# A change to a kernel

A Trainium2 kernel in raw Bass. Each change is traced through the code before it is run; then its result is given, and at the end why.

## The kernel

This version passes the check below. Parts that the changes do not touch are left out, as marked.

~~~python
from contextlib import ExitStack
import numpy as np
import concourse.bass as bass
from concourse import mybir
F32 = mybir.dt.float32
F32R = mybir.dt.float32r
BF16 = mybir.dt.bfloat16
U32 = mybir.dt.uint32
ALU = mybir.AluOpType
ACT = mybir.ActivationFunctionType
AX_X = mybir.AxisListType.X
P = 128
EPS = 1e-5
SENTINEL = -1.0e30
BLOCKED = "blocked"
TAKEN = -3.0e30
DMA_NS = 2500
LATE_NS = 0
HANDOVER_NS = 100
class Plan:
    def __init__(self):
        self.end = {}
    def after(self, marks):
        return max([self.end[(sem.name, value)] for sem, value in marks], default=0)
class Engine:
    def __init__(self, engine, sem, plan, usual_ns):
        self.engine, self.sem, self.count, self.seen = engine, sem, 0, {}
        self.plan, self.usual_ns, self.clock = plan, usual_ns, 0
    def wait(self, marks):
        for sem, value in marks:
            if self.seen.get(sem.name, 0) < value:
                self.seen[sem.name] = value
                self.engine.wait_ge(sem, value)
    def do(self, fn, after=(), reuse=(), ns=None):
        self.wait(after)
        self.wait(reuse)
        self.count += 1
        fn(self.engine).then_inc(self.sem, 1)
        self.clock = max(self.clock, self.plan.after(after), self.plan.after(reuse)) + (ns or self.usual_ns)
        self.plan.end[(self.sem.name, self.count)] = self.clock + HANDOVER_NS
        return (self.sem, self.count)
    def dma(self, fn, counter, after=(), reuse=()):
        self.wait(after)
        self.wait(reuse)
        counter.count += 16
        fn(self.engine).then_inc(counter.sem, 16)
        start = max(self.clock, self.plan.after(after), self.plan.after(reuse))
        self.clock = start + self.usual_ns
        self.plan.end[(counter.sem.name, counter.count)] = start + DMA_NS
        return (counter.sem, counter.count)
class Counter:
    def __init__(self, sem):
        self.sem, self.count = sem, 0
class Ring:
    def __init__(self, buffers):
        self.buffers, self.free = buffers, [()] * len(buffers)
        self.idle = list(range(len(buffers)))
    def take(self):
        i = self.idle.pop(0)
        return i, self.buffers[i], self.free[i]
    def give(self, i, marks):
        assert i not in self.idle
        self.free[i] = tuple(marks)
        self.idle.append(i)
def build(nc, x_in, ctx_in, ctxT_in, wqT_in, wkvT_in, woT_in, bq_in, bkv_in, bo_in, pw_in, uT_in,
          w1T_in, w2T_in, b2_in, rT_in, wg_in, wu_in, wd_in, wsgu_in, wsd_in, out_pad):
    NB, S, D = x_in.shape
    T = NB * S
    TILES = S // P
    DT = D // P
    H, HD = 16, D // 16
    PAIRS = H // 2
    HP = PAIRS // 2
    ROWS = P // 2
    L = w1T_in.shape[1]
    KR = 3
    NE = rT_in.shape[2]
    CAP = 128
    FH = wg_in.shape[2]
    FC = FH // 2
    ROW = D + NE + 1
    SLOTS = NE * CAP
    slots_dram = nc.dram_tensor("expert_slots", (SLOTS, ROW), F32, kind="Internal").ap()
    ctx = ExitStack()
    with ctx:
        def sb(name, shape, dt=F32):
            return ctx.enter_context(nc.sbuf_tensor(name, list(shape), dt))
        def ps(name):
            return ctx.enter_context(nc.psum_tensor(name, [P, 512], F32))
        def sem(name):
            return ctx.enter_context(nc.semaphore(name))
        plan = Plan()
        pe = Engine(nc.tensor, sem("pe_done"), plan, 100)
        dve = Engine(nc.vector, sem("dve_done"), plan, 200)
        act = Engine(nc.scalar, sem("act_done"), plan, 480)
        pool = Engine(nc.gpsimd, sem("pool_done"), plan, 1200)
        sp = Engine(nc.sync, sem("sp_done"), plan, 60)
        identr = sb("identr", (P, P), F32R)
        before = sb("before", (P, P), BF16)
# ... lines 100 to 119 left out
        X = Ring([sb(f"x{i}", (P, TILES, D)) for i in range(4)])
        xhat = Ring([sb(f"xhat{i}", (P, TILES, D)) for i in range(4)])
# ... lines 122 to 126 left out
        k1_raw = sb("k1_raw", (P, HP, S))
# ... lines 128 to 130 left out
        exps = sb("exps", (P, 3, TILES, 2, S))
        E = Ring([exps[:, i] for i in range(3)])
# ... lines 133 to 149 left out
        c3T = pw[0:L, :]
        row = Ring([sb(f"row{i}", (P, TILES, ROW)) for i in range(1)])
        router_mem = sb("router_mem", (P, 2, DT, S))
        xdT = router_mem[:, 0]
        lmax = sb("lmax", (P, TILES))
        prob = sb("prob", (P, TILES, NE))
        psum_ = sb("psum_", (P, TILES))
        ptop = sb("ptop", (P, TILES, 8))
        prep = sb("prep", (P, TILES, NE))
        pmask = sb("pmask", (P, TILES, NE))
        pmask_bf = sb("pmask_bf", (P, TILES, NE), BF16)
        tsum = sb("tsum", (P, TILES))
        seen_cnt = [sb(f"seen_cnt{i}", (P, NE)) for i in range(2)]
        pos = prob
        sval = prep
        stop8 = sb("stop8", (P, TILES, 8))
        sidx = Ring([sb(f"sidx{i}", (P, TILES, 8), U32) for i in range(2)])
        sT_a = router_mem[0:FC, 1]
        stage = [k1_raw[:, :, :].rearrange("p n s -> p (n s)"),
                 router_mem[:, :, :, :].rearrange("p a b s -> p (a b s)")]
        empty_rows = row.buffers[0][:, 0, :]
        NW = 2
        WE = 2 * DT * FH + 2 * D
        ew_mem = exps[:, :, :, :, :].rearrange("p i t k s -> p (i t k s)")[:, 0:NW * WE].rearrange(
            "p (i n) -> p i n", i=NW)
        ew_mem = [ew_mem[:, i, :] for i in range(NW)]
        ewg = [w[:, 0:DT * FH].rearrange("p (a f) -> p a f", a=DT) for w in ew_mem]
        ewu = [w[:, DT * FH:2 * DT * FH].rearrange("p (a f) -> p a f", a=DT) for w in ew_mem]
        ewd = [w[0:FC, 2 * DT * FH:WE].rearrange("p (a d) -> p a d", a=2) for w in ew_mem]
        NX = 2
        erow = [row.buffers[0][:, 0, :], row.buffers[0][:, 1, :]]
        eid = [sidx.buffers[0][:, 0, 0:1], sidx.buffers[0][:, 0, 1:2], sidx.buffers[0][:, 0, 2:3]]
        exT = [xhat.buffers[i][:, t, :] for i in range(2) for t in range(2)]
        ey = [X.buffers[i][:, 0, :] for i in range(3)]
        work = Ring([ps(f"work{i}") for i in range(4)])
        score = Ring([ps(f"score{i}") for i in range(2)])
        HB, HQ = 32, 4
        attn_out = [ps(f"attn_out{i}") for i in range(2)]
        def outT(g):
            return attn_out[g // 2][:, (g % 2) * S:(g % 2 + 1) * S]
        attn_out_free = [()] * TILES
        c_w = Counter(sem("weights_in"))
        c_stage = [Counter(sem(f"stage_in{i}")) for i in range(2)]
        c_x = [Counter(sem(f"x_in{i}")) for i in range(4)]
        c_ctxT = Counter(sem("ctxT_in"))
        c_ctx = Counter(sem("ctx_in"))
        c_k1 = Counter(sem("k1_in"))
        c_m = [Counter(sem(f"max_rows{i}")) for i in range(2)]
        c_init = Counter(sem("slots_init"))
        c_out = [Counter(sem(f"out_store{i}")) for i in range(2)]
        c_scat = [Counter(sem(f"dispatch{i}")) for i in range(2)]
        c_ew = [Counter(sem(f"expert_w{i}")) for i in range(NW)]
        c_er = [Counter(sem(f"expert_rows{i}")) for i in range(NX)]
        c_add = Counter(sem("combine"))
        ident0 = xhat.buffers[0][:, 0, 0:P]
        m_id0 = pool.do(lambda e: e.memset(ident0, 0.0))
        m_id = pool.do(lambda e: e.affine_select(out=ident0, in_=ident0, compare_op=ALU.not_equal,
                                                 fill=1.0, base=0, pattern=[[-1, P]], channel_multiplier=1),
                       after=[m_id0])
        m_id = m_idr = act.do(lambda e: e.copy(identr[:, :], ident0), after=[m_id])
        xhat.free[0] = (m_idr,)
        ident = identr[:, :].bitcast(F32)
        m_b0 = pool.do(lambda e: e.memset(before[:, :], 1.0))
        m_before = pool.do(lambda e: e.affine_select(out=before[:, :], in_=before[:, :], compare_op=ALU.is_ge,
                                                     fill=0.0, base=-1, pattern=[[1, P]],
                                                     channel_multiplier=-1), after=[m_b0])
        m_ones = pool.do(lambda e: e.memset(ones_bf[:, :], 1.0))
        m_mh = pool.do(lambda e: e.memset(minus_half[:, :], -0.5))
        m_tok0 = pool.do(lambda e: e.iota(token_no[:, :], [[0, 1]], base=0, channel_multiplier=1,
                                          allow_small_or_imprecise_dtypes=True))
        m_er0 = pool.do(lambda e: e.memset(empty_rows, 0.0))
        m_er = pool.do(lambda e: e.tensor_scalar(empty_rows[:, ROW - 1:ROW], token_no[:, :], float(T), None,
                                                 ALU.add), after=[m_er0, m_tok0])
        m_end = pool.do(lambda e: e.iota(expert_end[:, :], [[-CAP, NE]], base=SLOTS, channel_multiplier=0,
                                         allow_small_or_imprecise_dtypes=True))
        m_lr = pool.do(lambda e: e.memset(low_rows[:, :], 0.0), after=[m_end])
        for base in (0, ROWS):
            m_lr = pool.do(lambda e, b=base: e.memset(low_rows[b + 32:b + 64, :], -1.0), after=[m_lr])
            m_lr = pool.do(lambda e, b=base: e.affine_select(
                out=low_rows[b + 32:b + 64, :], in_=low_rows[b + 32:b + 64, :], compare_op=ALU.is_ge, fill=0.0,
                base=-16, pattern=[[0, 1]], channel_multiplier=1), after=[m_lr])
        m_or = pool.do(lambda e: e.memset(one_rows[:, :], 0.0), after=[m_lr])
        for base in (0, ROWS):
            m_or = pool.do(lambda e, b=base: e.memset(one_rows[b + 32:b + 64, :], 1.0), after=[m_or])
            m_or = pool.do(lambda e, b=base: e.affine_select(
                out=one_rows[b + 32:b + 64, :], in_=one_rows[b + 32:b + 64, :], compare_op=ALU.is_gt, fill=0.0,
                base=16, pattern=[[0, 1]], channel_multiplier=-1), after=[m_or])
        m_qz = []
        for t in stack.buffers:
            m_qz.append(dve.do(lambda e, t=t: e.memset(t[:, :, :].bitcast(F32), 0.0)))
        m_qz.append(pool.do(lambda e: e.memset(q_st[:, :, :, :].bitcast(F32), 0.0), after=[m_or]))
        for t in v_x:
            m_qz.append(dve.do(lambda e, t=t: e.memset(t[:, :, :, HD:HD + 1], 1.0)))
        m_qz.append(dve.do(lambda e: e.memset(zb[:, :, :, L:], SENTINEL)))
        m_qz.append(dve.do(lambda e: e.memset(top3[:, :, :, KR:], SENTINEL)))
        m_ao = [dve.do(lambda e, t=t: e.memset(t[:, :], 0.0)) for t in attn_out]
        m_cnt0 = dve.do(lambda e: e.memset(seen_cnt[0][:, :], 0.0))
        m_init = sp.dma(lambda e: e.dma_start(slots_dram.rearrange("(e c) f -> c e f", c=CAP),
                                              empty_rows.unsqueeze(1).broadcast_to([P, NE, ROW])),
                        c_init, after=[m_er])
        m_init = sp.dma(lambda e: e.dma_start(out_pad[T:T + CAP, :], empty_rows[:, 0:D]), c_init, after=[m_er])
        row.free[0] = (m_init,)
        def bcast(v, n):
            return v.rearrange("(a d) -> a d", a=1).broadcast_to([P, n])
        for dst, src in ((bq[:, :], bcast(bq_in, D)), (bkv[:, :], bcast(bkv_in, 2 * D)), (bo[:, :], bcast(bo_in, D)),
                         (b2[:, :], b2_in), (pw[:, :], pw_in), (uT[:, :], uT_in), (rT[:, :, :], rT_in),
                         (wsgu[:, :, :], wsgu_in), (wsd[:, :, :], wsd_in)):
            m_w = sp.dma(lambda e, d=dst, s=src: e.dma_start(d, s), c_w)
        _, wk, free = work.take()
        for dt in range(DT):
            m = pe.do(lambda e, wk=wk, dt=dt: e.matmul(wk[:, dt * 64:dt * 64 + 3 * L], pw[:, dt * P:(dt + 1) * P],
                                                      uT[:, :], start=True, stop=True), after=[m_w])
        gsrc = wk[:, 0:DT * 64].rearrange("p (t n) -> p t n", t=DT)[:, :, 0:3 * L]
        m1 = act.do(lambda e: e.copy(gT[0][:, :, :], gsrc), after=[m])
        m_g = dve.do(lambda e: e.tensor_tensor(gT[1][:, :, :], gsrc, gT[0][:, :, :].bitcast(F32), ALU.subtract),
                     after=[m, m1])
# ... lines 266 to 268 left out
        def load_parts(dst, src, n):
            nonlocal n_st
            i = n_st % 2
            n_st += 1
            buf = stage[i][:, 0:n]
            m = sp.dma(lambda e: e.dma_start(buf, src), c_stage[i], reuse=stage_free[i])
            mh = act.do(lambda e: e.copy(dst[0], buf), after=[m])
            ml = dve.do(lambda e: e.tensor_tensor(dst[1], buf, dst[0].bitcast(F32), ALU.subtract), after=[m, mh])
            stage_free[i] = (mh, ml)
            return ml
        def flat(t):
            return t.rearrange("p a b -> p (a b)")
        m_wq = load_parts([flat(w[:, :, :]) for w in wq], flat(wqT_in), DT * D)
        m_wkv = load_parts([flat(w[:, :, :]) for w in wkv], flat(wkvT_in), DT * 2 * D)
        m_wo = load_parts([flat(w[:, :, :]) for w in wo], flat(woT_in), DT * D)
        m_wmix = []
        mix_jobs = []
        for n, src in ((0, w1T_in), (1, w2T_in)):
            for l in range(0, L, 2):
                mix_jobs.append((n, l, src))
        def load_mix():
            nonlocal m_k1one
            for n, l, src in mix_jobs:
                m = load_parts([w[:, l:l + 2, :, :].rearrange("p l a b -> p (l a b)") for w in wmix[n]],
                               src[:, l:l + 2, :, :].rearrange("p l a b -> p (l a b)"), 2 * DT * D)
                m_wmix.append(m)
                yield stage_free[n_st % 2]
            m_k1one = dve.do(lambda e: e.memset(k1_raw[:, :, :], 1.0), reuse=stage_free[0])
            dstate["xdT"] = dstate["sT"] = stage_free[1]
        m_k1one = None
        def layer_norm(src, src_marks, dst, dst_free):
            im, mvb, fm = mv.take()
            iv, ve, fv = veps.take()
            ir, rs, fr = rstd.take()
            last = None
            for t in range(TILES):
                i, st, f = stats.take()
                m = dve.do(lambda e, st=st, t=t: e.bn_stats(st[:, :], src[:, t, :]), after=[src_marks[t]], ns=335)
                m = dve.do(lambda e, st=st, t=t: e.bn_aggr(mvb[:, t, :], st[:, :]), after=[m], reuse=fm, ns=75)
                stats.give(i, [m])
            m = dve.do(lambda e: e.tensor_scalar(ve[:, :], mvb[:, :, 1], EPS, None, ALU.add), after=[m], reuse=fv)
            m = pool.do(lambda e: e.tensor_tensor(rs[:, :], ve[:, :], minus_half[:, :], ALU.pow),
                        after=[m, m_mh], reuse=fr, ns=630)
            veps.give(iv, [m])
            out = []
            for t in range(TILES):
                out.append(dve.do(lambda e, t=t: e.tensor_scalar(dst[:, t, 0:D], src[:, t, :], mvb[:, t, 0:1],
                                                                rs[:, t:t + 1], ALU.subtract, ALU.mult),
                                  after=[m], reuse=dst_free, ns=323))
            mv.give(im, out)
            rstd.give(ir, out)
            return out
        def transposed(src, marks, both=False):
            i, wk, free = work.take()
            v = wk[:, :].rearrange("p (a b) -> p a b", a=DT)
            for t in range(TILES):
                for dt in range(DT):
                    m = pe.do(lambda e, t=t, dt=dt: e.transpose(v[:, dt, t * P:(t + 1) * P],
                                                                src[:, t, dt * P:(dt + 1) * P], ident),
                              after=[*(marks if both else [marks[t]]), m_id], reuse=free, ns=107)
            return i, v, m
        def claim(ring):
            while not ring.idle:
                yield BLOCKED
            return ring.take()
        def transposed_parts(src, marks, both=False):
            ip, (hi, lo), free = yield from claim(parts)
            i, v, m = transposed(src, marks, both)
            mh = act.do(lambda e: e.copy(hi[:, :, :], v[:, :, :]), after=[m], reuse=free)
            ml = dve.do(lambda e: e.tensor_tensor(lo[:, :, :], v[:, :, :], hi[:, :, :].bitcast(F32), ALU.subtract),
                        after=[m, mh], reuse=free, ns=602)
            work.give(i, [mh, ml])
            return ip, (hi, lo), ml, m
        TERMS = ((0, 0), (1, 0), (0, 1))
        def product3(out, left, right, after, reuse, ns=107):
            n = 0
            for a, b in TERMS:
                for dt in range(DT):
                    lhs, rhs = left(a, dt), right(b, dt)
                    m = pe.do(lambda e: e.matmul(out, lhs, rhs, start=(n == 0), stop=(n == 3 * DT - 1)),
                              after=after, reuse=reuse, ns=ns)
                    n += 1
            return m
# ... lines 352 to 565 left out
        def prepare():
            last = [None, None]
            for job in jobs:
                layer = job["layer"]
                while last[layer] and len(last[layer]["halves"]) < 2:
                    yield BLOCKED
                if last[layer]:
                    v_free[layer] = tuple(av for _, av in last[layer]["halves"])
                yield from (prepare_0 if layer == 0 else prepare_1)(job)
                last[layer] = job
                yield ()
        def raw_keys():
            while m_k1one is None:
                yield BLOCKED
            for layer, b in order:
                if layer == 1:
                    src = ctxT_in[b].rearrange("(n k r) s -> k r n s", k=2, r=HD)
                    for half in range(2):
                        i, raw, free = yield from claim(k1)
                        for k in range(2):
                            for r0 in (0, 16, 48):
                                m = sp.dma(lambda e, k=k, r0=r0, half=half: e.dma_start(
                                    raw[ROWS * k + r0:ROWS * k + r0 + 16, :, :],
                                    src[k][:, half * HP:(half + 1) * HP, :]), c_k1, after=[m_k1one], reuse=free)
                        k_raw.append((i, raw, m))
                        yield ()
        def attend_half(half):
            hs = hstate[half]
            hd = slice(half * P, (half + 1) * P)
            taken = 0
            for n, job in enumerate(jobs):
                while "q" not in job:
                    yield BLOCKED
                vx, v_marks = job["v"]
                k_marks, q_marks = [], []
                rd = []
                if job["layer"] == 0:
                    ikt, kt, mk = job["k"]
                    for t in range(TILES):
                        d, r = yield from stack_half(kt[:, t, hd], [mk[t]], t, half, False, k_st, hs["st"])
                        k_marks += d
                        rd += r
                    job.setdefault("k_read", []).append(rd)
                    if len(job["k_read"]) == 2:
                        xhat.give(ikt, [m for r in job["k_read"] for m in r])
                else:
                    pr = slice(half * HP, (half + 1) * HP)
                    while len(k_raw) <= 2 * job["b"] + half:
                        yield BLOCKED
                    ik, raw, mr = k_raw[2 * job["b"] + half]
                    yield [mr]
                    m1 = act.do(lambda e: e.copy(k_st[:, pr, :], raw[:, :, :]), after=[mr], reuse=hs["st"], ns=950)
                    m2 = dve.do(lambda e: e.scalar_tensor_tensor(k_st[:, pr, :], k_st[:, pr, :].bitcast(F32),
                                                                 low_rows[:, :], raw[:, :, :], ALU.mult, ALU.add),
                                after=[m1, m_lr], ns=1150)
                    k1.give(ik, [m2])
                    k_marks = [m2]
                ih, xh, mq = job["q"]
                rd = []
                for t in range(TILES):
                    d, r = yield from stack_half(xh[:, t, hd], [mq[t]], t, half, True, q_st, hs["st"])
                    q_marks += d
                    rd += r
                job.setdefault("q_read", []).append(rd)
                if len(job["q_read"]) == 2:
                    xhat.give(ih, [m for r in job["q_read"] for m in r])
                yield q_marks
                job["halves"].append((yield from attend(n, half, vx, q_marks, k_marks, v_marks)))
                yield ()
        def complete():
            nonlocal completed
            for n, job in enumerate(jobs):
                while len(job["halves"]) < 2:
                    yield BLOCKED
                ix, xb, mb = job["x"]
                out = [w for w, _ in job["halves"]]
                yield out
                if job["layer"] == 0:
                    ip, (hi, lo), mp, rdm = yield from transposed_parts(ctx_o, out, both=True)
                    ctx_o_free[:] = [rdm]
                    completed = n
                    yield [mp]
                    marks = []
                    for t in range(TILES):
                        i, wk, free = work.take()
                        tk = slice(t * P, (t + 1) * P)
                        m = product3(wk[:, 0:D], lambda a, dt, tk=tk: (hi, lo)[a][:, dt, tk],
                                     lambda a, dt: wo[a][:, dt, :], after=[mp, m_wo], reuse=free)
                        r = dve.do(lambda e, wk=wk, t=t: e.tensor_tensor(xb[:, t, :], xb[:, t, :], wk[:, 0:D],
                                                                         ALU.add), after=[m, mb], ns=335)
                        work.give(i, [r])
                        marks.append(r)
                    parts.give(ip, [m])
                    xs[job["b"]] = (ix, xb, marks)
                    emitted["A"] = job["b"]
                else:
                    mo = pool.do(lambda e: e.tensor_tensor(xb[:, :, :], xb[:, :, :], ctx_o[:, :, :], ALU.add),
                                 after=out, reuse=mb)
                    ctx_o_free[:] = [mo]
                    completed = n
                    xs[job["b"]] = (ix, xb, [mo, mo])
                    emitted["C"] = job["b"]
                yield ()
# ... lines 669 to 739 left out
        def mix(b):
            ix, xb, mx = xs[b]
            ip, hi, lo, mp, iC, C, mC, mh = routed[b]
            ih, hb, fh = yield from claim(xhat)
            out, ml = yield from mixture(0, hi, lo, mp, C, mC, hb, [None, None], fh)
            parts.give(ip, [ml])
            mg = act.do(lambda e: e.activation(hb[:, :, :], hb[:, :, :], ACT.Gelu), after=out)
            i, wk, free = work.take()
            for t in range(TILES):
                m = pe.do(lambda e, t=t: e.transpose(wk[0:L, t * P:(t + 1) * P], C[:, t, 2, :], ident),
                          after=[mC], reuse=free)
            mc = act.do(lambda e: e.copy(c3T[:, :], wk[0:L, 0:S]), after=[m], reuse=bstate["c3"])
            work.give(i, [mc])
            i, wk, free = work.take()
            for t in range(TILES):
                m = pe.do(lambda e, t=t: e.matmul(wk[:, t * D:(t + 1) * D], c3T[:, t * P:(t + 1) * P], b2[:, :],
                                                  start=True, stop=True), after=[mc, m_w], reuse=free)
            bstate["c3"] = (m,)
            first = []
            for t in range(TILES):
                first.append(dve.do(lambda e, t=t: e.tensor_tensor(xb[:, t, :], xb[:, t, :],
                                                                   wk[:, t * D:(t + 1) * D], ALU.add),
                                    after=[m, mx[t]], reuse=mh))
            work.give(i, first)
            yield [mg]
            ip, (hi, lo), mp, rdm = yield from transposed_parts(hb, [mg, mg])
            xhat.give(ih, [rdm])
            yield [mp]
            out, ml = yield from mixture(1, hi, lo, mp, C, mC, xb, first, ())
            parts.give(ip, [ml])
            C_buf.give(iC, [m, *out])
            xs[b] = (ix, xb, out)
            emitted["B"] = b
            yield ()
        dstate = {"xdT": (), "sT": (), "cnt": m_cnt0, "out": [], "route": ()}
        def stage_d(b):
            ix, xb, mx = xs[b]
            ir, rw, fr = row.take()
            mh = layer_norm(xb, mx, rw, fr)
            yield mh
            i, v, m = transposed(rw, mh)
            mT_ = act.do(lambda e: e.copy(xdT[:, :, :], v[:, :, :]), after=[m], reuse=dstate["xdT"])
            work.give(i, [mT_])
            yield [mT_]
            i, wk, free = work.take()
            for t in range(TILES):
                for dt in range(DT):
                    m = pe.do(lambda e, t=t, dt=dt: e.matmul(wk[:, t * NE:(t + 1) * NE],
                                                             xdT[:, dt, t * P:(t + 1) * P], rT[:, dt, :],
                                                             start=(dt == 0), stop=(dt == DT - 1)),
                              after=[mT_, m_w], reuse=free)
            lg = wk[:, 0:TILES * NE].rearrange("p (t n) -> p t n", t=TILES)
            ma = dve.do(lambda e: e.tensor_reduce(lmax[:, :], lg, AX_X, ALU.max), after=[m], reuse=dstate["route"])
            ms = dve.do(lambda e: e.tensor_tensor(prob[:, :, :], lg,
                                                  lmax[:, :].unsqueeze(2).broadcast_to([P, TILES, NE]),
                                                  ALU.subtract), after=[ma])
            work.give(i, [ms])
            me = act.do(lambda e: e.activation(prob[:, :, :], prob[:, :, :], ACT.Exp), after=[ms])
            yield [me]
            m = dve.do(lambda e: e.tensor_reduce(psum_[:, :], prob[:, :, :], AX_X, ALU.add), after=[me])
            m = dve.do(lambda e: e.reciprocal(psum_[:, :], psum_[:, :]), after=[m])
            mp = dve.do(lambda e: e.tensor_tensor(prob[:, :, :], prob[:, :, :],
                                                  psum_[:, :].unsqueeze(2).broadcast_to([P, TILES, NE]), ALU.mult),
                        after=[m])
            for t in range(TILES):
                mt = dve.do(lambda e, t=t: e.max(ptop[:, t, :], prob[:, t, :]), after=[mp])
            for t in range(TILES):
                mr = dve.do(lambda e, t=t: e.match_replace(out=prep[:, t, :], in_to_replace=ptop[:, t, :],
                                                           in_values=prob[:, t, :], imm_value=-1.0), after=[mt])
            mk = dve.do(lambda e: e.tensor_scalar(pmask[:, :, :], prep[:, :, :], 0.0, None, ALU.is_lt), after=[mr])
            mkb = pool.do(lambda e: e.tensor_copy(pmask_bf[:, :, :], pmask[:, :, :]), after=[mk])
            m = dve.do(lambda e: e.tensor_reduce(tsum[:, :], ptop[:, :, :], AX_X, ALU.add), after=[mt])
            m = dve.do(lambda e: e.reciprocal(tsum[:, :], tsum[:, :]), after=[m])
            m = dve.do(lambda e: e.tensor_tensor(prob[:, :, :], prob[:, :, :],
                                                 tsum[:, :].unsqueeze(2).broadcast_to([P, TILES, NE]), ALU.mult),
                       after=[m])
            mw = dve.do(lambda e: e.tensor_tensor(rw[:, :, D:D + NE], prob[:, :, :], pmask[:, :, :], ALU.mult),
# ... lines 817 to 864 left out
            for half in range(2):
                i, wk, free = work.take()
                for f in range(2):
                    c0 = half * FH + f * FC
                    for dt in range(DT):
                        m = pe.do(lambda e, wk=wk, f=f, dt=dt, c0=c0: e.matmul(
                            wk[0:FC, f * S:(f + 1) * S], wsgu[:, dt, c0:c0 + FC], xdT[:, dt, :],
                            start=(dt == 0), stop=(dt == DT - 1)), after=[mT_, m_w], reuse=free, ns=253)
                banks.append((i, wk, m))
                yield ()
            dstate["xdT"] = (m,)
            (ig, gk, mg), (iu, uk, mu) = banks
            gv = gk[0:FC, :].rearrange("p (f s) -> p f s", f=2)
            uv = uk[0:FC, :].rearrange("p (f s) -> p f s", f=2)
            ma = act.do(lambda e: e.activation(sT_a[:, :, :], gv, ACT.Tanh, scale=0.5), after=[mg],
                        reuse=dstate["sT"])
            mb = dve.do(lambda e: e.scalar_tensor_tensor(sT_a[:, :, :], sT_a[:, :, :], 1.0, gv, ALU.add, ALU.mult),
                        after=[ma, mg], ns=600)
            mc = dve.do(lambda e: e.scalar_tensor_tensor(sT_a[:, :, :], sT_a[:, :, :], 0.5, uv, ALU.mult, ALU.mult),
                        after=[mb, mu], ns=600)
            work.give(ig, [ma, mb])
            work.give(iu, [mc])
            yield [mc]
            i, wk, free = work.take()
            for t in range(TILES):
                for f in range(2):
                    m = pe.do(lambda e, t=t, f=f: e.matmul(wk[:, t * D:(t + 1) * D], sT_a[:, f, t * P:(t + 1) * P],
                                                           wsd[:, f, :], start=(f == 0), stop=(f == 1)),
                              after=[mc, m_w], reuse=free)
            dstate["sT"] = (m,)
            mo = dve.do(lambda e: e.tensor_tensor(xb[:, :, :], xb[:, :, :], wk[:, :].rearrange(
                "p (t d) -> p t d", t=TILES), ALU.add), after=[m, *mh])
            work.give(i, [mo])
            mst = sp.dma(lambda e: e.dma_start(out_pad[b * S:(b + 1) * S, :].rearrange("(t p) d -> p t d", p=P),
                                               xb[:, :, :]), c_out[b % 2], after=[mo])
            X.give(ix, [mst])
            dstate["out"].append(mst)
            dstate["scat"] = dstate.get("scat", []) + [msc]
            yield ()
        def load_expert(n):
            i = n % NW
            sp.dma(lambda e: e.dma_start(ewg[i][:, :, :], wg_in[n].rearrange("(a p) f -> p a f", p=P)), c_ew[i],
                   reuse=ew_free[i])
            sp.dma(lambda e: e.dma_start(ewu[i][:, :, :], wu_in[n].rearrange("(a p) f -> p a f", p=P)), c_ew[i])
            return sp.dma(lambda e: e.dma_start(ewd[i][:, :, :], wd_in[n].rearrange("(a p) d -> p a d", p=FC)),
                          c_ew[i])
        def together(*streams):
            ready = [0] * len(streams)
            alive = list(range(len(streams)))
            blocked = set()
            while alive:
                n = min((j for j in alive if j not in blocked), key=lambda j: max(ready[j] + streams[j][1], pe.clock))
                try:
                    y = next(streams[n][0])
                    if y is BLOCKED:
                        blocked.add(n)
                    else:
                        ready[n] = plan.after(y)
                        blocked.clear()
                except StopIteration:
                    alive.remove(n)
                    blocked.clear()
        def routes():
            for b in range(NB):
                while emitted["A"] < b:
                    yield BLOCKED
                yield from route(b)
                yield ()
        def mixtures():
            for b in range(NB):
                while len(m_wmix) < len(mix_jobs):
                    yield BLOCKED
                while len(routed) <= b:
                    yield BLOCKED
                yield from mix(b)
        def dispatches():
            for b in range(NB):
                while emitted["C"] < b:
                    yield BLOCKED
                yield from stage_d(b)
        together((complete(), 0), (attend_half(0), 0), (attend_half(1), 0), (prepare(), 0), (raw_keys(), 0),
                 (routes(), 0), (dispatches(), 0), (mixtures(), LATE_NS), (load_mix(), 0))
        ew_marks = {}
        quiet = [(q.sem, q.count) for q in (pe, dve, act, pool)]
        ew_free = [tuple(quiet)] * NW
        for n in range(NW):
            ew_marks[n] = load_expert(n)
        gathered = [*dstate["out"][-2:], *dstate["scat"][-2:]]
        last_add = None
        quiet = [(q.sem, q.count) for q in (pe, dve, act, pool)]
        er_free = [tuple(quiet)] * NX
        ey_free = [tuple(quiet)] * 3
        exT_free = [tuple(quiet)] * 4
        id_free = [tuple(quiet)] * NX
        def load_rows(n):
            i = n % NX
            return sp.dma(lambda e: e.dma_start(erow[i], slots_dram[n * CAP:(n + 1) * CAP, :]), c_er[i],
                          after=gathered, reuse=er_free[i])
        er_marks = {n: load_rows(n) for n in range(1)}
        hid_free = [tuple(quiet)] * 2
        for n in range(NE):
            if n + 1 < NE:
                er_marks[n + 1] = load_rows(n + 1)
            rwt, mr = erow[n % NX], er_marks[n]
            mi = dve.do(lambda e, n=n, rwt=rwt: e.tensor_copy(eid[n % NX], rwt[:, ROW - 1:ROW]), after=[mr],
                        reuse=id_free[n % NX])
            i, wk, free = work.take()
            for dt in range(DT):
                m = pe.do(lambda e, dt=dt, wk=wk, rwt=rwt: e.transpose(wk[:, dt * P:(dt + 1) * P],
                                                                      rwt[:, dt * P:(dt + 1) * P], ident),
                          after=[mr], reuse=free)
            xT = exT[n % 4].rearrange("p (a t) -> p a t", a=DT)
            mt = act.do(lambda e, wk=wk, xT=xT: e.copy(xT, wk[:, 0:D].rearrange("p (a t) -> p a t", a=DT)),
                        after=[m], reuse=exT_free[n % 4])
            work.give(i, [mt])
            i, wk, free = work.take()
            w = n % NW
            for j, (wt, f) in enumerate(((ewg[w], 0), (ewg[w], 1), (ewu[w], 0), (ewu[w], 1))):
                for dt in range(DT):
                    m = pe.do(lambda e, wk=wk, j=j, wt=wt, f=f, dt=dt, xT=xT: e.matmul(
                        wk[0:FC, j * P:(j + 1) * P], wt[:, dt, f * FC:(f + 1) * FC], xT[:, dt, :],
                        start=(dt == 0), stop=(dt == DT - 1)), after=[mt, ew_marks[n]], reuse=free)
            exT_free[n % 4] = (m,)
            gv = wk[0:FC, 0:2 * P].rearrange("p (f s) -> p f s", f=2)
            uv = wk[0:FC, 2 * P:4 * P].rearrange("p (f s) -> p f s", f=2)
            act_h = sT_a[:, :, (n % 2) * P:(n % 2 + 1) * P]
            mul_h = sT_a[:, :, (n % 2) * P:(n % 2 + 1) * P]
            ma = act.do(lambda e, gv=gv, h=act_h: e.activation(h, gv, ACT.Silu), after=[m],
                        reuse=hid_free[n % 2])
            mb = dve.do(lambda e, uv=uv, h=act_h, o=mul_h: e.tensor_tensor(o, h, uv, ALU.mult), after=[ma, m],
                        reuse=hid_free[n % 2])
            work.give(i, [ma, mb])
            i, wk, free = work.take()
            for f in range(2):
                m = pe.do(lambda e, wk=wk, f=f, o=mul_h, w=w: e.matmul(wk[:, 0:D], o[:, f, :], ewd[w][:, f, :],
                                                                    start=(f == 0), stop=(f == 1)),
                          after=[mb], reuse=free)
            ew_free[w] = (m,)
            hid_free[n % 2] = (m, mb)
            if n + NW < NE:
                ew_marks[n + NW] = load_expert(n + NW)
            y = ey[n % 3]
            my = dve.do(lambda e, wk=wk, n=n, rwt=rwt, y=y: e.tensor_scalar(y, wk[:, 0:D], rwt[:, D + n:D + n + 1],
                                                                          None, ALU.mult), after=[m],
                        reuse=ey_free[n % 3])
            work.give(i, [my])
            er_free[n % NX] = (my, mi, mt)
            last_add = pool.dma(lambda e, n=n, y=y: e.indirect_dma_start(
                out=out_pad, out_offset=bass.IndirectOffsetOnAxis(ap=eid[n % NX], axis=0), in_=y, in_offset=None,
                bounds_check=T + CAP - 1, oob_is_err=True, compute_op=ALU.add), c_add, after=[my, mi] + (
                    [last_add] if last_add else gathered))
            ey_free[n % 3] = (last_add,)
            id_free[n % NX] = (last_add,)
        pool.wait([last_add])
        sp.wait([last_add, m_init])
def kernel(**inputs):
    import concourse.bacc as bacc
    from concourse.bass_utils import run_bass_kernel_spmd
    a = {k: np.asarray(v) for k, v in inputs.items()}
    def split_rows(w):
        return np.ascontiguousarray(w.reshape(-1, P, w.shape[1]).transpose(1, 0, 2))
    def mixture_rows(w):
        n, o, i = w.shape
        return np.ascontiguousarray(w.transpose(0, 2, 1).reshape(n, i // P, P, o).transpose(2, 0, 1, 3))
    fc = a["L1_ffn_ws_down"].shape[0] // 2
    arrays = {
        "x": a["x"],
        "ctx": a["ctx_1024"],
        "ctxT": np.ascontiguousarray(a["ctx_1024"].transpose(0, 2, 1)),
        "wqT": split_rows(a["L0_xattn_Wq"].T),
        "wkvT": split_rows(np.concatenate([a["L0_xattn_Wk"].T, a["L0_xattn_Wv"].T], 1)),
        "woT": split_rows(a["L0_xattn_Wo"].T),
        "bq": a["L0_xattn_bq"],
        "bkv": np.concatenate([a["L0_xattn_bk"], a["L0_xattn_bv"]]),
        "bo": a["L0_xattn_bo"],
        "pw": a["L0_ffn_P_w"],
        "uT": np.ascontiguousarray(np.concatenate([a["L0_ffn_U1"], a["L0_ffn_U2"], a["L0_ffn_U3"]]).T),
        "w1T": mixture_rows(a["L0_ffn_W1"]),
        "w2T": mixture_rows(a["L0_ffn_W2"]),
        "b2": a["L0_ffn_b2"],
        "rT": split_rows(a["L1_ffn_router_w"].T),
        "wg": a["L1_ffn_w_gate"],
        "wu": a["L1_ffn_w_up"],
        "wd": a["L1_ffn_w_down"],
        "wsgu": split_rows(a["L1_ffn_ws_gate_up"]),
        "wsd": np.ascontiguousarray(a["L1_ffn_ws_down"].reshape(2, fc, -1).transpose(1, 0, 2)),
    }
    nc = bacc.Bacc("TRN2", target_bir_lowering=False, num_devices=1, dynamic_dma_scratch_size=4096)
    args = [nc.dram_tensor("in_" + n, v.shape, mybir.dt.from_np(v.dtype), kind="ExternalInput").ap()
            for n, v in arrays.items()]
    nb, s, d = a["x"].shape
    out = nc.dram_tensor("out", (nb * s + P, d), F32, kind="ExternalOutput").ap()
    build(nc, *args, out)
    r = run_bass_kernel_spmd(nc, [{"in_" + n: v for n, v in arrays.items()}], core_ids=[0])
    return r.results[0]["out"][:nb * s].reshape(nb, s, d)
~~~

## The check

Each version is built for the chip and then run in the instruction-level simulator with its race detector on. The run must end, and the outputs must be finite and agree with the reference within bounds. A version can fail by a data race, a semaphore race, a deadlock, NaN or inf, wrong values, a read of memory that it has not written, or a refusal by the build. The simulator fills memory that was never written with NaN and refuses most reads of bytes that still belong to an earlier tile.

## Change 1, to the kernel above

~~~diff
--- before.py
+++ after.py
@@ -168,19 +168,18 @@
         stage = [k1_raw[:, :, :].rearrange("p n s -> p (n s)"),
                  router_mem[:, :, :, :].rearrange("p a b s -> p (a b s)")]
         empty_rows = row.buffers[0][:, 0, :]
-        NW = 2
-        WE = 2 * DT * FH + 2 * D
-        ew_mem = exps[:, :, :, :, :].rearrange("p i t k s -> p (i t k s)")[:, 0:NW * WE].rearrange(
-            "p (i n) -> p i n", i=NW)
-        ew_mem = [ew_mem[:, i, :] for i in range(NW)]
-        ewg = [w[:, 0:DT * FH].rearrange("p (a f) -> p a f", a=DT) for w in ew_mem]
-        ewu = [w[:, DT * FH:2 * DT * FH].rearrange("p (a f) -> p a f", a=DT) for w in ew_mem]
-        ewd = [w[0:FC, 2 * DT * FH:WE].rearrange("p (a d) -> p a d", a=2) for w in ew_mem]
-        NX = 2
-        erow = [row.buffers[0][:, 0, :], row.buffers[0][:, 1, :]]
-        eid = [sidx.buffers[0][:, 0, 0:1], sidx.buffers[0][:, 0, 1:2], sidx.buffers[0][:, 0, 2:3]]
-        exT = [xhat.buffers[i][:, t, :] for i in range(2) for t in range(2)]
-        ey = [X.buffers[i][:, 0, :] for i in range(3)]
+        NW, NX, NY = 3, 4, 3
+        exps_flat = exps[:, :, :, :, :].rearrange("p i t k s -> p (i t k s)")
+        WGU = 2 * DT * FH
+        ewgu = [exps_flat[:, i * WGU:(i + 1) * WGU].rearrange("p (u a f) -> p u a f", u=2, a=DT) for i in range(NW)]
+        down_mem = [exps_flat[0:FC, NW * WGU:NW * WGU + 2 * D].rearrange("p (a d) -> p a d", a=2),
+                    xhat.buffers[2][0:FC], xhat.buffers[3][0:FC]]
+        rows_mem = k1_raw[:, :, :].rearrange("p n s -> p (n s)")
+        erow = [row.buffers[0][:, 0, :], row.buffers[0][:, 1, :], rows_mem[:, 0:ROW], rows_mem[:, ROW:2 * ROW]]
+        eid = [sidx.buffers[0][:, 0, i:i + 1] for i in range(NX)]
+        exT = [xhat.buffers[i][:, t, :].rearrange("p (a t) -> p a t", a=DT) for i in range(2) for t in range(2)]
+        ehid = [sT_a[:, :, i * P:(i + 1) * P] for i in range(2)]
+        ey = [X.buffers[i][:, 0, :] for i in range(NY)]
         work = Ring([ps(f"work{i}") for i in range(4)])
         score = Ring([ps(f"score{i}") for i in range(2)])
         HB, HQ = 32, 4
@@ -244,11 +243,6 @@
         m_qz.append(dve.do(lambda e: e.memset(top3[:, :, :, KR:], SENTINEL)))
         m_ao = [dve.do(lambda e, t=t: e.memset(t[:, :], 0.0)) for t in attn_out]
         m_cnt0 = dve.do(lambda e: e.memset(seen_cnt[0][:, :], 0.0))
-        m_init = sp.dma(lambda e: e.dma_start(slots_dram.rearrange("(e c) f -> c e f", c=CAP),
-                                              empty_rows.unsqueeze(1).broadcast_to([P, NE, ROW])),
-                        c_init, after=[m_er])
-        m_init = sp.dma(lambda e: e.dma_start(out_pad[T:T + CAP, :], empty_rows[:, 0:D]), c_init, after=[m_er])
-        row.free[0] = (m_init,)
         def bcast(v, n):
             return v.rearrange("(a d) -> a d", a=1).broadcast_to([P, n])
         for dst, src in ((bq[:, :], bcast(bq_in, D)), (bkv[:, :], bcast(bkv_in, 2 * D)), (bo[:, :], bcast(bo_in, D)),
@@ -287,7 +281,7 @@
             for l in range(0, L, 2):
                 mix_jobs.append((n, l, src))
         def load_mix():
-            nonlocal m_k1one
+            nonlocal m_k1one, m_init
             for n, l, src in mix_jobs:
                 m = load_parts([w[:, l:l + 2, :, :].rearrange("p l a b -> p (l a b)") for w in wmix[n]],
                                src[:, l:l + 2, :, :].rearrange("p l a b -> p (l a b)"), 2 * DT * D)
@@ -295,7 +289,12 @@
                 yield stage_free[n_st % 2]
             m_k1one = dve.do(lambda e: e.memset(k1_raw[:, :, :], 1.0), reuse=stage_free[0])
             dstate["xdT"] = dstate["sT"] = stage_free[1]
-        m_k1one = None
+            sp.dma(lambda e: e.dma_start(slots_dram.rearrange("(e c) f -> c e f", c=CAP),
+                                         empty_rows.unsqueeze(1).broadcast_to([P, NE, ROW])), c_init, after=[m_er])
+            m_init = sp.dma(lambda e: e.dma_start(out_pad[T:T + CAP, :], empty_rows[:, 0:D]), c_init)
+            row.give(0, [m_init])
+        m_k1one = m_init = None
+        row.take()
         def layer_norm(src, src_marks, dst, dst_free):
             im, mvb, fm = mv.take()
             iv, ve, fv = veps.take()
@@ -774,7 +773,7 @@
         dstate = {"xdT": (), "sT": (), "cnt": m_cnt0, "out": [], "route": ()}
         def stage_d(b):
             ix, xb, mx = xs[b]
-            ir, rw, fr = row.take()
+            ir, rw, fr = yield from claim(row)
             mh = layer_norm(xb, mx, rw, fr)
             yield mh
             i, v, m = transposed(rw, mh)
@@ -901,13 +900,6 @@
             dstate["out"].append(mst)
             dstate["scat"] = dstate.get("scat", []) + [msc]
             yield ()
-        def load_expert(n):
-            i = n % NW
-            sp.dma(lambda e: e.dma_start(ewg[i][:, :, :], wg_in[n].rearrange("(a p) f -> p a f", p=P)), c_ew[i],
-                   reuse=ew_free[i])
-            sp.dma(lambda e: e.dma_start(ewu[i][:, :, :], wu_in[n].rearrange("(a p) f -> p a f", p=P)), c_ew[i])
-            return sp.dma(lambda e: e.dma_start(ewd[i][:, :, :], wd_in[n].rearrange("(a p) d -> p a d", p=FC)),
-                          c_ew[i])
         def together(*streams):
             ready = [0] * len(streams)
             alive = list(range(len(streams)))
@@ -944,79 +936,81 @@
                 yield from stage_d(b)
         together((complete(), 0), (attend_half(0), 0), (attend_half(1), 0), (prepare(), 0), (raw_keys(), 0),
                  (routes(), 0), (dispatches(), 0), (mixtures(), LATE_NS), (load_mix(), 0))
-        ew_marks = {}
-        quiet = [(q.sem, q.count) for q in (pe, dve, act, pool)]
-        ew_free = [tuple(quiet)] * NW
-        for n in range(NW):
-            ew_marks[n] = load_expert(n)
         gathered = [*dstate["out"][-2:], *dstate["scat"][-2:]]
-        last_add = None
-        quiet = [(q.sem, q.count) for q in (pe, dve, act, pool)]
-        er_free = [tuple(quiet)] * NX
-        ey_free = [tuple(quiet)] * 3
-        exT_free = [tuple(quiet)] * 4
-        id_free = [tuple(quiet)] * NX
+        quiet = tuple((q.sem, q.count) for q in (pe, dve, act, pool))
+        free = {name: [quiet] * 4 for name in ("weights", "rows", "ids", "xT", "hidden", "y")}
+        weights, rows, ids, transposes, hidden = {}, {}, {}, {}, {}
+        def load_expert(n):
+            i = n % NW
+            sp.dma(lambda e: e.dma_start(ewgu[i][:, 0], wg_in[n].rearrange("(a p) f -> p a f", p=P)), c_ew[i],
+                   reuse=free["weights"][i])
+            sp.dma(lambda e: e.dma_start(ewgu[i][:, 1], wu_in[n].rearrange("(a p) f -> p a f", p=P)), c_ew[i])
+            weights[n] = sp.dma(lambda e: e.dma_start(down_mem[i], wd_in[n].rearrange("(a p) d -> p a d", p=FC)),
+                                c_ew[i])
         def load_rows(n):
             i = n % NX
-            return sp.dma(lambda e: e.dma_start(erow[i], slots_dram[n * CAP:(n + 1) * CAP, :]), c_er[i],
-                          after=gathered, reuse=er_free[i])
-        er_marks = {n: load_rows(n) for n in range(1)}
-        hid_free = [tuple(quiet)] * 2
-        for n in range(NE):
-            if n + 1 < NE:
-                er_marks[n + 1] = load_rows(n + 1)
-            rwt, mr = erow[n % NX], er_marks[n]
-            mi = dve.do(lambda e, n=n, rwt=rwt: e.tensor_copy(eid[n % NX], rwt[:, ROW - 1:ROW]), after=[mr],
-                        reuse=id_free[n % NX])
-            i, wk, free = work.take()
+            rows[n] = sp.dma(lambda e: e.dma_start(erow[i], slots_dram[n * CAP:(n + 1) * CAP, :]), c_er[i],
+                             after=gathered, reuse=free["rows"][i])
+        def turn_rows(n):
+            i, xT = n % NX, exT[n % 4]
+            ids[n] = dve.do(lambda e: e.tensor_copy(eid[i], erow[i][:, ROW - 1:ROW]), after=[rows[n]],
+                            reuse=free["ids"][i])
+            iw, wk, fw = work.take()
             for dt in range(DT):
-                m = pe.do(lambda e, dt=dt, wk=wk, rwt=rwt: e.transpose(wk[:, dt * P:(dt + 1) * P],
-                                                                      rwt[:, dt * P:(dt + 1) * P], ident),
-                          after=[mr], reuse=free)
-            xT = exT[n % 4].rearrange("p (a t) -> p a t", a=DT)
-            mt = act.do(lambda e, wk=wk, xT=xT: e.copy(xT, wk[:, 0:D].rearrange("p (a t) -> p a t", a=DT)),
-                        after=[m], reuse=exT_free[n % 4])
-            work.give(i, [mt])
-            i, wk, free = work.take()
-            w = n % NW
-            for j, (wt, f) in enumerate(((ewg[w], 0), (ewg[w], 1), (ewu[w], 0), (ewu[w], 1))):
-                for dt in range(DT):
-                    m = pe.do(lambda e, wk=wk, j=j, wt=wt, f=f, dt=dt, xT=xT: e.matmul(
-                        wk[0:FC, j * P:(j + 1) * P], wt[:, dt, f * FC:(f + 1) * FC], xT[:, dt, :],
-                        start=(dt == 0), stop=(dt == DT - 1)), after=[mt, ew_marks[n]], reuse=free)
-            exT_free[n % 4] = (m,)
-            gv = wk[0:FC, 0:2 * P].rearrange("p (f s) -> p f s", f=2)
-            uv = wk[0:FC, 2 * P:4 * P].rearrange("p (f s) -> p f s", f=2)
-            act_h = sT_a[:, :, (n % 2) * P:(n % 2 + 1) * P]
-            mul_h = sT_a[:, :, (n % 2) * P:(n % 2 + 1) * P]
-            ma = act.do(lambda e, gv=gv, h=act_h: e.activation(h, gv, ACT.Silu), after=[m],
-                        reuse=hid_free[n % 2])
-            mb = dve.do(lambda e, uv=uv, h=act_h, o=mul_h: e.tensor_tensor(o, h, uv, ALU.mult), after=[ma, m],
-                        reuse=hid_free[n % 2])
-            work.give(i, [ma, mb])
-            i, wk, free = work.take()
+                m = pe.do(lambda e, dt=dt: e.transpose(wk[:, dt * P:(dt + 1) * P], erow[i][:, dt * P:(dt + 1) * P],
+                                                       ident), after=[rows[n]], reuse=fw)
+            transposes[n] = act.do(lambda e: e.copy(xT, wk[:, 0:D].rearrange("p (a t) -> p a t", a=DT)), after=[m],
+                                   reuse=free["xT"][n % 4])
+            work.give(iw, [transposes[n]])
+        def gate_and_up(n):
+            xT, w, h = exT[n % 4], ewgu[n % NW], ehid[n % 2]
+            iw, wk, fw = work.take()
+            for u in range(2):
+                for f in range(2):
+                    j = 2 * u + f
+                    for dt in range(DT):
+                        m = pe.do(lambda e, u=u, f=f, j=j, dt=dt: e.matmul(
+                            wk[0:FC, j * P:(j + 1) * P], w[:, u, dt, f * FC:(f + 1) * FC], xT[:, dt, :],
+                            start=(dt == 0), stop=(dt == DT - 1)), after=[transposes[n], weights[n]], reuse=fw)
+            free["xT"][n % 4] = (m,)
+            v = wk[0:FC, :].rearrange("p (u f s) -> p u f s", u=2, f=2)
+            ma = act.do(lambda e: e.activation(h, v[:, 0], ACT.Silu), after=[m], reuse=free["hidden"][n % 2])
+            hidden[n] = dve.do(lambda e: e.tensor_tensor(h, h, v[:, 1], ALU.mult), after=[ma, m])
+            work.give(iw, [ma, hidden[n]])
+        def down_and_add(n):
+            i, y, h = n % NX, ey[n % NY], ehid[n % 2]
+            iw, wk, fw = work.take()
             for f in range(2):
-                m = pe.do(lambda e, wk=wk, f=f, o=mul_h, w=w: e.matmul(wk[:, 0:D], o[:, f, :], ewd[w][:, f, :],
-                                                                    start=(f == 0), stop=(f == 1)),
-                          after=[mb], reuse=free)
-            ew_free[w] = (m,)
-            hid_free[n % 2] = (m, mb)
-            if n + NW < NE:
-                ew_marks[n + NW] = load_expert(n + NW)
-            y = ey[n % 3]
-            my = dve.do(lambda e, wk=wk, n=n, rwt=rwt, y=y: e.tensor_scalar(y, wk[:, 0:D], rwt[:, D + n:D + n + 1],
-                                                                          None, ALU.mult), after=[m],
-                        reuse=ey_free[n % 3])
-            work.give(i, [my])
-            er_free[n % NX] = (my, mi, mt)
-            last_add = pool.dma(lambda e, n=n, y=y: e.indirect_dma_start(
-                out=out_pad, out_offset=bass.IndirectOffsetOnAxis(ap=eid[n % NX], axis=0), in_=y, in_offset=None,
-                bounds_check=T + CAP - 1, oob_is_err=True, compute_op=ALU.add), c_add, after=[my, mi] + (
-                    [last_add] if last_add else gathered))
-            ey_free[n % 3] = (last_add,)
-            id_free[n % NX] = (last_add,)
-        pool.wait([last_add])
-        sp.wait([last_add, m_init])
+                m = pe.do(lambda e, f=f: e.matmul(wk[:, 0:D], h[:, f, :], down_mem[n % NW][:, f, :],
+                                                  start=(f == 0), stop=(f == 1)), after=[hidden[n]], reuse=fw)
+            free["weights"][n % NW] = free["hidden"][n % 2] = (m,)
+            my = dve.do(lambda e: e.tensor_scalar(y, wk[:, 0:D], erow[i][:, D + n:D + n + 1], None, ALU.mult),
+                        after=[m], reuse=free["y"][n % NY])
+            work.give(iw, [my])
+            free["rows"][i] = (my, ids[n], transposes[n])
+            done = pool.dma(lambda e: e.indirect_dma_start(
+                out=out_pad, out_offset=bass.IndirectOffsetOnAxis(ap=eid[i], axis=0), in_=y, in_offset=None,
+                bounds_check=T + CAP - 1, oob_is_err=True, compute_op=ALU.add), c_add,
+                after=[my, ids[n], *last_add])
+            free["y"][n % NY] = free["ids"][i] = (done,)
+            last_add[:] = [done]
+        last_add = [*gathered]
+        for n in range(NW):
+            load_expert(n)
+            load_rows(n)
+        for n in range(NE + 2):
+            if n < NE:
+                turn_rows(n)
+                if n + NW < NE:
+                    load_rows(n + NW)
+            if 0 <= n - 1 < NE:
+                gate_and_up(n - 1)
+            if n >= 2:
+                down_and_add(n - 2)
+                if n - 2 + NW < NE:
+                    load_expert(n - 2 + NW)
+        pool.wait(last_add)
+        sp.wait([*last_add, m_init])
 def kernel(**inputs):
     import concourse.bacc as bacc
     from concourse.bass_utils import run_bass_kernel_spmd
~~~

### Trace

1. Hunks in the diff's order.
   - Views: `NW, NX, NY = 3, 4, 3`. `ewgu` and one down buffer lie in `exps`, and two down buffers in `xhat.buffers[2]` and `[3]`. `erow` has four slots, two in `row` and two in `k1_raw`. There are four `eid` columns. `ehid` lies in `sT_a`.
   - The `m_init` DMAs leave the prologue for the end of `load_mix`. `row.take()` holds the ring until `row.give(0, [m_init])`.
   - `stage_d` claims `row` instead of taking it.
   - The old `load_expert` goes.
   - The expert loop becomes `turn_rows`, `gate_and_up`, `down_and_add`, skewed over `NE + 2` trips. `c_ew` now has 3 semaphores and `c_er` has 4.

2. Shapes. `transposed` splits 512 columns into DT blocks of S, and each t fills P columns with TILES = 2, so S = 256, DT = 2, D = 256. `exps` holds 3·2·2·256 = 3072 columns. The new use is 12·FH + 512, which needs FH ≤ 213; the old use only needed FH ≤ 256. FH comes from an input whose shape is not printed, so this stays open. Keeping exactly one down buffer in `exps` fits a size such as 192 (2816 columns).
   - `xhat.buffers[2][0:FC]` is [FC, 2, 256], the shape of the down source.
   - `rows_mem` needs 2·(257 + NE) of 1024 columns, which allows NE up to 255.

3. Could the moved initialisation be missed by a scatter? `empty_rows` is written by Pool under `m_er`, and both DMAs stand behind that wait on SP. No `stage_d` can claim `row` before the give, and its `layer_norm` writes with `dst_free` equal to `(m_init,)`, value 32 on `c_init`, which needs both DMAs complete. The scatter's own lines are left out, but the claimed row's data follows that wait. `load_mix` depends on no dispatch, so the block on `row` ends.

4. Do the new homes still hold live data when the first loads are issued? `quiet` holds the last counts of PE, DVE, Act and Pool. `load_expert(0)` on SP waits them through `reuse=free["weights"][i]`. The raw key DMAs into `k1_raw` were consumed by `m1` and `m2`, which `quiet` covers. `gathered` adds the last output stores and scatters before any `load_rows`. That closes first use.

5. Weight slots. `down_and_add(0)` runs in trip 2 and sets `free["weights"][0] = (m,)`; only then does the same trip call `load_expert(3)`, slot 0. In trip 5, `down_and_add(3)` precedes `load_expert(6)`. The release is always recorded before the reuse. `c_ew` gets three DMAs per load, and the only wait is on the third's count, 48 at first.

6. Hidden, xT, ids and y. `gate_and_up(2)` in trip 3 reuses hidden slot 0, whose mark was set in trip 2. `turn_rows(4)` in trip 4 reuses `exT[0]`, marked by `gate_and_up(0)` in trip 1, and `eid[0]`, marked by the add of expert 0 in trip 2. `y` slot 0 returns at expert 3, trip 5, after that add. These marks are current.

7. Row slots, the same question: is the release recorded before the reload? Slot is `i = n % NX`, with four slots.
   - Before the loop: loads 0, 1, 2 into slots 0, 1, 2.
   - Trip 0: `turn_rows(0)`, then `load_rows(3)`, slot 3, first use.
   - Trip 1: `turn_rows(1)`, then `load_rows(4)`, slot 0. It passes `reuse=free["rows"][0]`.
   - The only write of that entry is `free["rows"][i] = (my, ids[n], transposes[n])` in `down_and_add(0)`, which is called in trip 2.
   So in trip 1 the entry is still the initial `quiet`, whose counts SP has already waited.

8. Does another SP wait hold load 4 back? SP's order is three weight DMAs, rows 0, three, rows 1, three, rows 2, rows 3, rows 4. Their marks are `quiet` and `gathered`, all passed by rows 0. The first SP wait on an expert result is `load_expert(3)` in trip 2, after rows 4. Nothing orders rows 4 behind the copy to `eid[0]`, the transposes of `erow[0]`, or the scale `erow[i][:, D + n:D + n + 1]` of expert 0. It is not ordered behind load 0's completion either: the Trainium skill's DMA page says DMAs on one queue are not ordered in their writes, only a completion semaphore orders them.

9. Could NE be 4 or less, so that `if n + NW < NE` skips it? `ptop` takes eight maxima of `prob[:, t, :]` and `match_replace` marks those eight, so the router is built for at least eight experts. Rows 4 is issued.

10. A middle trip: trip 5 calls `load_rows(8)`, slot 0, guarded by expert 0's marks, while expert 4's scale is read in trip 6 by `down_and_add(4)`. The guard is always one expert generation old. Over the last trips, loads stop once `n + NW` reaches NE.

11. Semaphore side: loads 0 and 4 both add 16 to `c_er[0]` with no wait between, while DVE and PE wait for 16. Mixed increments could satisfy that wait, so a semaphore race is also there. It has the same root.

12. Ranking. Two SP DMAs write `erow[0]`, and DVE and PE read it, with no ordering against rows 4. The overlapping writes meet as soon as rows 4 is issued, before the wait for 16 on `c_er[0]` need be met, and the unordered reads by expert 0 remain even if those writes were taken as ordered. The semaphore race comes second, wrong gate values third, and the unprinted FH bound is a lesser risk. The forecast is a data race on the row slots.

Verdict before the run: it fails with a data race (chance of passing: 4 in 100).

### Result

The version failed with a data race.

~~~text
RaceCondition: Single-core race (core 0)
WRITE(row0) without proper synchronization with prior op READ(row0) which is DVE instruction #6395, but this WRITE is only synchronized with DVE instructions through #6394. The current op is SDMA packets on HWDGE queue of SP (qSPDynamicHW) engines 0,1,2,3,4,5,6,7,8,9,10,11,12,13,14,15 (#1063 on engine 0).
Prior Instruction I-41456 : DVE TensorCopy wait:S[dve_done]>=6394 out=[dt.uint32@sidx0_set:[[16, 128], [1, 1]]] in=[dt.float32@row0_set+320:[[642, 128], [1, 1]]]  update:S[dve_done]++1
Current Instruction I-41474 :  SP DMACopy out=[dt.float32@row0_set:[[642, 128], [1, 321]]] in=[dt.float32@expert_slots_set+164352:[[321, 128], [1, 321]]] queue=qSPDynamicHW mode=Copy oob_is_err=True cce_op=AluOpType.bypass single_packet=False ant_dge_precooked=True  update:S[expert_rows0]+=16
~~~

## Trying a fix

Steps 7 and 8 found this. The TensorCopy, DVE #6395, reads `row0` at +320 for `ids[0]`. The DMA reads slots from 164352 = 512·321, so it is `load_rows(4)`, holding only the `quiet` count 6394. The reload must follow `down_and_add(0)`.

~~~diff
--- before.py
+++ after.py
@@ -999,9 +999,9 @@
             load_expert(n)
             load_rows(n)
+        for n in range(NW, NX):
+            load_rows(n)
         for n in range(NE + 2):
             if n < NE:
                 turn_rows(n)
-                if n + NW < NE:
-                    load_rows(n + NW)
             if 0 <= n - 1 < NE:
                 gate_and_up(n - 1)
@@ -1010,4 +1010,6 @@
                 if n - 2 + NW < NE:
                     load_expert(n - 2 + NW)
+                if n - 2 + NX < NE:
+                    load_rows(n - 2 + NX)
         pool.wait(last_add)
         sp.wait([*last_add, m_init])
~~~

Four loads fill the four slots. Each reload now follows the `down_and_add` that records its slot's readers, so both the bytes and the `c_er` increments are ordered after expert n - 2. Rows 4 arrive in trip 2, before `turn_rows(4)`, and SP waits only on work already issued, so no cycle forms. No space is added. The later adds and weight reloads, possibly unchecked by the stopped run, are the remaining risk. Chance of passing: 90 in 100.

The patched version passed the check.

The pass confirms that the reloads are ordered, and the later adds and weight reloads that the forecast left open ran clean; the patched version was not run on a chip. The patch cures the fault. It gives up some lookahead: from expert 4 on, a row load is issued two trips before its `turn_rows` instead of three, and SP takes the release of the same trip's `down_and_add`. The other rings need no mending.

## Why change 1 failed

The rule is in the code: a reload needs the marks of the slot's last readers, so it has to be called after the line that records them. The kernel before the change loaded `n + 1` into the other of two slots only after trip `n - 1` had set its marks.

A chip is exposed too (not run): SP has no wait on expert 0's readers, so the DMA may overwrite the rows before the transposes or the scale at `D + n` read them.

The trace in hindsight. The trace's forecast was right, by the right cause: steps 7 and 8 decided it.

Step 12 ranked the data race first, rightly, and put the two writes of `erow[0]` ahead of the reads. The message pairs the rows 4 write with a read of `row0`, a pair step 8 had named. The two writes are unordered as well, since a write after an earlier write is not ordered even within one ring.

Step 9's bound holds: 321 − 256 − 1 gives NE = 64. Step 2's open FH bound is settled, since the patched version passes with the same views. Step 11's semaphore race was not reported; in the patched version, load 4 waits on readers that had themselves waited for load 0, so it is absent. Step 3 left the scatter's lines unseen. Step 10's "always" is too wide: for rows 4 to 7 the guard is `quiet`, not an earlier expert's marks.

To carry over. When a loop is skewed into stages over buffer rings, check for each reload that the call which records the slot's release comes before the call that reads it, be it in an earlier trip or earlier in the same trip. A prefetch distance taken from another ring's depth can run ahead of that record.
